# A change to a kernel

A Trainium2 kernel in raw Bass. Each change is traced through the code before it is run; then its result is given, and at the end why.

## The inputs

The reference program's inputs, by name, type and shape:

~~~text
x: float32 [12500, 32]
src: int32 [200000]
dst: int32 [200000]
edge_attr_32: float32 [200000, 32]
edge_attr_4: float32 [200000, 4]
L0_gnn_W1: float32 [32, 64]
L0_gnn_b1: float32 [64]
L0_gnn_W2: float32 [64, 256]
L0_gnn_b2: float32 [256]
L0_gnn_si_w0: float32 [8, 8]
L0_gnn_si_w1: float32 [8, 8]
L1_gnn_eps: float32 [1]
~~~

## The kernel

This version passes the check below. Parts that the changes do not touch are left out, as marked.

~~~python
from contextlib import ExitStack
import numpy as np
import concourse.bass as bass
from concourse import mybir
from concourse.alu_op_type import AluOpType as ALU
F32 = mybir.dt.float32
I32 = mybir.dt.int32
BF16 = mybir.dt.bfloat16
F16 = mybir.dt.float16
ACT = mybir.ActivationFunctionType
AX = mybir.AxisListType
P = 128
N_NODES, D = 12500, 32
N_EDGES, D_EDGE, D_MLP, MUL = 200000, 32, 64, 8
SLOTS = -(-N_NODES // P)
NODES = SLOTS * P
TILES = 8
GROUP = TILES * P
QUAD = TILES // 2 * P
SUBS = P // D_EDGE
SUB = GROUP // SUBS
GROUPS = 2 * -(-N_EDGES // (2 * GROUP))
EDGES = GROUPS * GROUP
PAIRS = GROUPS // 2
WIN = P
W_NUMEL = 4 * MUL * MUL
ALPHA = 0.25
C110 = 1.0 / float(np.sqrt(3.0))
SI_SCALE = 1.0 / float(np.sqrt(MUL))
EPS = 1e-5
TO_INTEGER = 1.5 * 2.0 ** 23
CHUNK = 16
CHUNKS = -(-SLOTS // CHUNK)
PARTS = 3
STEPS = [0, 16, 32, 48, 64, 80, 92, SLOTS]
BANK_SLOTS = 5
OUT_CHUNK = 3 * BANK_SLOTS
OUT_CHUNKS = -(-SLOTS // OUT_CHUNK)
SPLIT = PARTS * D
SPAN = 12
BANK = 512
SLOTS_BANK = -(-SLOTS // 3)
BANK_KEYS = SLOTS_BANK * SPAN
COUNTED = 3 * BANK_KEYS
GATHERED = 6
CTILES = 2 * TILES - GATHERED
SPREAD = CTILES * SPAN
FAR_COL, ANY_COL, BASE_COL, LO_COL = 2, 6, 7, 8
ROW = LO_COL + CTILES + CTILES % 2
PRE = 4
FIRST_PRE = 2
ONLINE = CTILES - PRE
SPOTS = (2, 2, 2, 2, 2, 2)
ROUNDS = 3 * PRE
KEYED = 4
AHEAD = 2
WINDOWS_AT = ONLINE // 2 - 1
ADD_AT = WINDOWS_AT + 2
TURN_AT = WINDOWS_AT - 1
HALVES = [(0, GATHERED // 2), (GATHERED // 2, GATHERED)]
def online_tiles(i):
    return range(CTILES) if isinstance(i, int) and i < FIRST_PRE else range(PRE, CTILES)
def online_before(i):
    if isinstance(i, int) and i < FIRST_PRE:
        return CTILES * i
    return ONLINE * i + FIRST_PRE * PRE
def piece(i, k):
    steps = len(online_tiles(i))
    return range(SLOTS * k // steps, SLOTS * (k + 1) // steps)
def build(nc, x, src, src_gathered, dst_gathered, src_counted, dst_counted, dst_groups, dst_tiles, edge_t, sh, w1, b1, w2, b2, si0, si1, eps, out):
    table_1 = nc.dram_tensor("table_1", (NODES, D), F32).ap()
    table_2 = nc.dram_tensor("table_2", (NODES, SPLIT), BF16).ap()
    pre_table = nc.dram_tensor("pre_table", (PAIRS, P, PRE * COUNTED), BF16).ap()
    group_table = nc.dram_tensor("group_table", (PAIRS * ROW,), I32).ap()
    ctx = ExitStack()
    with ctx:
        def sb(name, shape, dt=F32):
            return ctx.enter_context(nc.sbuf_tensor(name, shape, dt))
        def ps(name, shape):
            return ctx.enter_context(nc.psum_tensor(name, shape, F32))
        def sem(name):
            return ctx.enter_context(nc.semaphore(name))
        x_nm = sb("x_nm", [P, SLOTS, D])
        by_node = lambda ap: ap.rearrange("p (s d) -> p s d", d=D)
        space_nodes = sb("space_nodes", [P, 2 * SLOTS * D])
        space_edges = sb("space_edges", [P, max(CTILES * COUNTED // 2, 5120)])
        h_nm = by_node(space_nodes[:, 0:SLOTS * D])
        scratch = by_node(space_nodes[:, SLOTS * D:])
        counts = [space[:, 0:CTILES * COUNTED // 2].bitcast(BF16)
                  .rearrange("p (t s n) -> p t s n", t=CTILES, n=SPAN)
                  for space in (space_edges, space_nodes)]
        h_split = sb("h_split", [P, SLOTS, SPLIT], BF16)
        part = [h_split[:, :, n * D:(n + 1) * D] for n in range(PARTS)]
        staged = [space_nodes[:, u * PRE * COUNTED // 2:(u + 1) * PRE * COUNTED // 2].bitcast(BF16)
                  .rearrange("p (t n) -> p t n", t=PRE) for u in range(2)]
        taken_split = [0]
        def in_split(n):
            a = taken_split[0]
            taken_split[0] = a + n
            return h_split[:, :, :].rearrange("p s d -> p (s d)").bitcast(F32)[:, a:a + n]
        dst_g = h_split[0:PAIRS, :, :].rearrange("p s d -> p (s d)").bitcast(I32)[:, 0:2 * GROUP]\
            .rearrange("p (j e) -> p j e", j=2)
        stat = sb("stat", [P, 4, SLOTS])
# ... lines 104 to 141 left out
        def in_keys(*shape):
            a, n = taken[0], int(np.prod(shape))
            taken[0] = a + n
            dims = " ".join(f"d{k}" for k in range(len(shape)))
            sizes = {f"d{k}": v for k, v in enumerate(shape)}
            return space_keys[:, a:a + n].rearrange(f"p ({dims}) -> p {dims}", **sizes)
        counted_t = sb("counted_t", [SPLIT, SPREAD])
        counted_sb = [sb(f"counted_sb{u}", [SPREAD, SPLIT]) for u in range(2)]
        tile_iota = sb("tile_iota", [SPREAD, CTILES], I32)
        tile_below = sb("tile_below", [SPREAD, CTILES])
        tile_mask = sb("tile_mask", [SPREAD, CTILES])
        tile_node = sb("tile_node", [SPREAD, CTILES])
        node_in_tile = sb("node_in_tile", [SPREAD, 1])
        column = sb("column", [SPREAD, PAIRS])
        place = [sb(f"place{u}", [SPREAD, WIN]) for u in range(2)]
        z_split = [sb(f"z_split{u}", [P, GATHERED, SPLIT], BF16) for u in range(2)]
        z_fallback = sb("z_fallback", [P, CTILES, SPLIT], BF16)
        idx_fallback = sb("idx_fallback", [P, CTILES], I32)
        idx = [sb(f"idx{j}", [P, TILES], I32) for j in range(2)]
# ... lines 161 to 164 left out
        hid = [space_edges[:, q * QUAD:(q + 1) * QUAD] for q in range(2)]
        onehot = [sb(f"onehot{j}", [P, TILES, WIN]) for j in range(2)]
        msg = [in_keys(TILES, D) for j in range(2)]
        onehot_2 = [oh[:, :, :].rearrange("p t n -> p (t n)")[:, 0:GATHERED * WIN // 2].bitcast(BF16)
                    .rearrange("p (t n) -> p t n", n=WIN) for oh in onehot]
        distance = space_edges[:, 1024:2048].rearrange("p (t n) -> p t n", n=WIN)
        z_v = in_keys(2, 3, TILES // 2, MUL)
        z_s = in_keys(TILES, 2 * MUL)
        v_sh = in_keys(TILES, MUL, 3)
        products_a, products_bc = space_edges[:, 2048:3072], space_edges[:, 3072:5120]
        prod_a = [space_edges[:, 2048 + 512 * q:2560 + 512 * q]
                  .rearrange("p (t o i) -> p t o i", o=MUL, i=2 * MUL) for q in range(2)]
        prod_bc = [space_edges[:, 3072 + 1024 * q:4096 + 1024 * q]
                   .rearrange("p (t c o i) -> p t c o i", c=4, o=MUL, i=MUL) for q in range(2)]
        iota_key_i = h_split[:, :, :].rearrange("p s d -> p (s d)")[:, 4 * GROUP:4 * GROUP + 2 * COUNTED]\
            .bitcast(I32)
        key_tmp = [space_edges[:, 1024 + 1000 * n:1024 + 1000 * n + PAIRS * CTILES] for n in range(2)]
        sums = in_keys(TILES, 4, MUL)
        p_sh = in_keys(TILES, 3, MUL)
        far = sb("far", [P, CTILES])
        onehot_far = [in_split(TILES * WIN).rearrange("p (t n) -> p t n", n=WIN),
                      onehot[0][:, :, :].rearrange("p t n -> p (t n)")[:, GATHERED * WIN // 2:TILES * WIN]
                      .bitcast(BF16).rearrange("p (t n) -> p t n", n=WIN)]
        offset = space_nodes[:, PRE * COUNTED:PRE * COUNTED + PAIRS * CTILES]
        of_tile_sb = offset[0:SPREAD, :].rearrange("p (i t) -> p i t", t=CTILES)
        pre_part = [in_split(PRE * P // 2).bitcast(BF16).rearrange("p (t n) -> p t n", n=P) for u in range(2)]
        pre_key = [in_split(COUNTED // 2).bitcast(BF16) for t in range(PRE)]
        rows_of = [slice(SPLIT, P), slice(0, SPLIT)]
        acc_sb = sb("acc_sb", [P, NODES + WIN])
        acc = [acc_sb[rows_of[k], :] for k in range(2)]
        banks = [ps(f"banks{q}", [P, 3 * BANK]) for q in range(2)]
        w_ps = [b[:, 0:2 * BANK].rearrange("p (t n) -> p t n", n=W_NUMEL) for b in banks]
        ht_ps = [b[:, 2 * BANK:] for b in banks]
        hid_ps = [banks[1][q * D_MLP:(q + 1) * D_MLP, 2 * BANK:] for q in range(2)]
        counts_ps = [b[:, :].rearrange("p (b n) -> p b n", n=BANK) for b in banks]
        nm_ps = [counts_ps[c // 3 % 2][:, c % 3, :] for c in range(len(STEPS) - 1)]
        win_bank = ps("win_bank", [P, BANK])
        win_ps = win_bank[:, 0:WIN]
        counted_win_ps = win_bank[rows_of[1], WIN:2 * WIN]
        last_bank = ps("last_bank", [P, BANK])
        far_ps = [win_bank[rows_of[0], WIN:2 * WIN], win_ps[rows_of[1], :]]
        pre_ps = [banks[0][:, 2 * BANK:2 * BANK + BANK_KEYS], last_bank[:, 0:BANK_KEYS]]
        counted_ps = last_bank[0:SPLIT, 0:SPREAD]
        turned_ps = win_bank[0:SPREAD, 2 * WIN:2 * WIN + SPLIT]
        s_x = sem("s_x")
        s_weights = sem("s_weights")
        s_dst = sem("s_dst")
        s_group_out = sem("s_group_out")
        s_group_in = sem("s_group_in")
        s_si = sem("s_si")
        s_iota = sem("s_iota")
        s_iota_f = sem("s_iota_f")
        s_ident = sem("s_ident")
        s_zero = sem("s_zero")
        s_ones = sem("s_ones")
        s_lo_hi = sem("s_lo_hi")
        s_past = sem("s_past")
        s_w2 = sem("s_w2")
        s_inv = sem("s_inv")
        s_flags = sem("s_flags")
        s_eps = sem("s_eps")
        s_base = sem("s_base")
        s_tables = sem("s_tables")
        s_ln = sem("s_ln")
        s_sq = sem("s_sq")
        s_std = sem("s_std")
        s_h = sem("s_h")
        s_table = [sem("s_table1"), sem("s_table2")]
        s_ht = sem("s_ht")
        s_ht_sb = sem("s_ht_sb")
        s_si_mm = sem("s_si_mm")
        s_x1 = sem("s_x1")
        s_nm = [sem("s_nm1"), sem("s_nm2")]
        s_nm_add = [sem("s_nm_add1"), sem("s_nm_add2")]
        s_x3 = sem("s_x3")
        s_total = sem("s_total")
# ... lines 241 to 288 left out
        s_counts_out = sem("s_counts_out")
        s_counted = sem("s_counted")
        s_counted_t = sem("s_counted_t")
        s_turned = sem("s_turned")
        s_counted_sb = sem("s_counted_sb")
# ... lines 294 to 299 left out
        def _(sp):
# ... lines 301 to 315 left out
            def loads(g, i, j, first):
                if not first:
                    sp.wait_ge(s_z[0][j], 16 * TILES * i)
                sp.dma_start(idx[j][:, :], src[g, :, :]).then_inc(s_idx[0][j], 16)
                if not first:
                    sp.wait_ge(s_hid_mm, 2 * g - 2)
                sp.dma_start(edge_sb[j][:, :], edge_t[g, :, :]).then_inc(s_edge[j], 16)
                if not first:
                    sp.wait_ge(s_msg, g - 1)
                sp.dma_start(sh_sb[j][:, :, :], sh[g, :, :, :]).then_inc(s_sh[j], 16)
# ... lines 326 to 335 left out
            def pre_out(i, u):
                sp.wait_ge(s_pre_staged, ROUNDS * (i - FIRST_PRE + 1))
                sp.dma_start(pre_table[i, :, :], staged[u][:, :, :].rearrange("p t n -> p (t n)"))\
                  .then_inc(s_pre_out, 16)
# ... lines 340 to 356 left out
            for c, (a, b) in enumerate(zip(STEPS, STEPS[1:])):
                sp.wait_ge(s_split, c + 1)
                sp.dma_start(table_2.rearrange("(p s) d -> p s d", s=SLOTS)[:, a:b, :],
                             h_split[:, a:b, :]).then_inc(s_table[1], 16)
            def idx_in(i, u, gathers):
                sp.wait_ge(s_z[1][u], 16 * GATHERED * gathers)
                sp.dma_start(idx[u][:, 0:GATHERED], src_gathered[i, :, :]).then_inc(s_idx[1][u], 16)
            def pre_in(i, u):
                sp.wait_ge(s_counted, i - 1)
                sp.dma_start(counts[u][:, 0:PRE, :, :].rearrange("p t s n -> p (t s n)"),
                             pre_table[i, :, :]).then_inc(s_pre_in[u], 16)
# ... lines 368 to 382 left out
        def _(pool):
            pool.iota(iota_i[:, :], pattern=[[1, P]], base=0, channel_multiplier=0).then_inc(s_iota, 1)
            pool.iota(iota_key_i, pattern=[[1, COUNTED]], base=0, channel_multiplier=0)\
                .then_inc(s_iota, 1)
            pool.iota(tile_iota[:, :], pattern=[[-SPAN, CTILES]], base=0, channel_multiplier=1)\
                .then_inc(s_iota, 1)
            pool.memset(identity[:, :], 0.0).then_inc(s_ident, 1)
# ... lines 390 to 413 left out
            def gather(k, table_dram, z, i, j):
                pool.wait_ge(s_idx[k][j], 16 * (i + 1))
                pool.sem_inc(s_started, 1)
                for t in range(TILES):
                    pool.indirect_dma_start(
                        out=z[j][:, t, :], out_offset=None, in_=table_dram,
                        in_offset=bass.IndirectOffsetOnAxis(ap=idx[j][:, t:t + 1], axis=0),
                    ).then_inc(s_z[k][j], 16)
# ... lines 422 to 428 left out
            for c, (a, b) in enumerate(zip(STEPS, STEPS[1:])):
# ... lines 430 to 433 left out
                pool.tensor_tensor(part[2][:, a:b, :], scratch[:, a:b, :], part[1][:, a:b, :], ALU.subtract)\
                    .then_inc(s_split, 1)
            pool.wait_ge(s_table[1], 16 * (len(STEPS) - 1))
            def fallback(i):
                flag = pool.value_load(table[0:1, i, FAR_COL + 3:FAR_COL + 4], min_val=0, max_val=1)
                with pool.If(flag):
                    rows = pool.value_load(fallback_rows[0:1, bass.ds(i, 1)], min_val=0,
                                           max_val=16 * CTILES * PAIRS)
                    if not isinstance(i, int) or i >= 1:
                        pool.wait_ge(s_win[1], i)
                        pool.sem_inc(s_started, 1)
# ... lines 445 to 453 left out
            def gather_pair(n, u):
                pool.wait_ge(s_idx[1][u], 16 * (n + 1))
                pool.sem_inc(s_started, 1)
                for t in range(GATHERED):
                    pool.indirect_dma_start(
                        out=z_split[u][:, t, :], out_offset=None, in_=table_2,
                        in_offset=bass.IndirectOffsetOnAxis(ap=idx[u][:, t:t + 1], axis=0),
                    ).then_inc(s_z[1][u], 16)
# ... lines 462 to 473 left out
        def _(act):
            def norm(k):
                act.wait_ge(s_ln, 3 * k + 2)
                act.activation(scratch[:, :, :], h_nm[:, :, :], ACT.Square).then_inc(s_sq, 1)
                act.wait_ge(s_ln, 3 * k + 3)
                act.wait_ge(s_eps, 1)
                act.activation(stat[:, 2, :], stat[:, 1, :], ACT.Sqrt, bias=eps_ln[:, :],
                               scale=1.0 / D).then_inc(s_std, 1)
            norm(0)
            for n in range(-(-SLOTS // 4)):
                rows = min(4, SLOTS - 4 * n) * D
                act.wait_ge(s_ht, n + 1)
                if n >= 2:
                    act.wait_ge(s_si_mm, n - 1)
                act.activation(h_t[0:rows, n % 2, :], ht_ps[n % 2][0:rows, 0:P], ACT.Copy,
                               scale=SI_SCALE).then_inc(s_ht_sb, 1)
            act.wait_ge(s_weights, 16 * (SUBS + 4))
            act.wait_ge(s_ones, 2)
            def hidden(g, first):
                for q in range(2):
                    act.wait_ge(s_hid_mm, 2 * g + q + 1)
                    if not first:
                        act.wait_ge(s_w_mm, 2 * g + q - 1)
                    act.activation(hid[q][0:D_MLP, :], hid_ps[q], ACT.Relu,
                                   bias=b1_sb[:, :]).then_inc(s_hid, 1)
            def one_hot(g, j):
                if not (isinstance(g, int) and g == 0):
                    act.wait_ge(s_onehot[0], g)
                for t in range(TILES):
                    act.activation(distance[:, t, :], neg_iota[:, :], ACT.Abs, scale=-1.0,
                                   bias=neg_loc[:, bass.ds(g * TILES + t, 1)]).then_inc(s_distance, 1)
                if not isinstance(g, int) or g >= 2:
                    act.wait_ge(s_win[0], g - 1)
                act.wait_ge(s_distance, TILES * (g + 1))
                act.activation(onehot[j][:, :, :], distance[:, :, :], ACT.Relu, bias=1.0,
                               scale=-1.0).then_inc(s_onehot[0], 1)
            def scaled(g, i, j):
                act.wait_ge(s_z[0][j], 16 * TILES * (i + 1))
                act.wait_ge(s_sh[j], 16 * (i + 1))
                if not (isinstance(g, int) and g == 0):
                    act.wait_ge(s_prod, 2 * g)
                for t in range(TILES):
                    act.activation(z_v[:, t // 4, :, t % 4, :],
                                   z[j][:, t, 0:3 * MUL].rearrange("p (m i) -> p m i", m=3), ACT.Copy,
                                   scale=sh_sb[j][:, t, 0:1]).then_inc(s_scaled, 1)
            def staging(i, u, spot):
                first = sum(SPOTS[0:spot])
                for r in range(first, first + SPOTS[spot]):
                    act.wait_ge(s_pre_mm, ROUNDS * (i - FIRST_PRE) + r + 1)
                    if r == 0 and (not isinstance(i, int) or i >= FIRST_PRE + 2):
                        act.wait_ge(s_pre_out, 16 * (i - FIRST_PRE - 1))
                    t, b = divmod(r, 3)
                    act.activation(staged[u][:, t, b * BANK_KEYS:(b + 1) * BANK_KEYS],
                                   pre_ps[(ROUNDS * u + r) % 2], ACT.Copy).then_inc(s_pre_staged, 1)
            def group(i, u, j):
                pre = not isinstance(i, int) or i >= FIRST_PRE
                hidden(2 * i + j, False)
                if j == 0 and (not isinstance(i, int) or i - 1 >= FIRST_PRE):
                    staging(i - 1, 1 - u, 5)
                if j == 1 and pre:
                    staging(i, u, 2)
                one_hot(2 * i + j, j)
                if pre:
                    staging(i, u, 3 * j)
                    staging(i, u, 3 * j + 1)
                scaled(2 * i + j, i, j)
# ... lines 540 to 554 left out
            with act.Fori(3, PAIRS // 2) as n:
                for u in range(2):
                    for j in range(2):
                        group(2 * n + u, u, j)
            staging(PAIRS - 1, (PAIRS - 1) % 2, 5)
            steps = list(zip(STEPS, STEPS[1:]))
            def deviation(c):
                a, b = steps[c]
                act.wait_ge(s_var, c + 1)
                act.activation(stat[:, 2, a:b], stat[:, 1, a:b], ACT.Sqrt, bias=eps_ln[:, :],
                               scale=1.0 / D).then_inc(s_std, 1)
            def squares(c):
                a, b = steps[c]
                act.wait_ge(s_centered, c + 1)
                act.activation(scratch[:, a:b, :], h_nm[:, a:b, :], ACT.Square).then_inc(s_sq, 1)
            def high(c):
                a, b = steps[c]
                act.wait_ge(s_h, 1 + c + 1)
                act.activation(part[0][:, a:b, :], h_nm[:, a:b, :], ACT.Copy).then_inc(s_high, 1)
            def middle(c):
                a, b = steps[c]
                act.wait_ge(s_rest, c + 1)
                act.activation(part[1][:, a:b, :], scratch[:, a:b, :], ACT.Copy).then_inc(s_middle, 1)
            n_steps = len(steps)
            for c in range(n_steps + 2):
                if 0 <= c - 1 < n_steps:
                    deviation(c - 1)
                if 0 <= c - 2:
                    middle(c - 2)
                if c < n_steps:
                    squares(c)
                if 0 <= c - 1 < n_steps:
                    high(c - 1)
            def counted_out(i):
                act.wait_ge(s_counted, i - 1)
                if not isinstance(i, int) or i >= 3:
                    act.wait_ge(s_turned, i - 2)
                act.activation(counted_t[:, :], counted_ps, ACT.Copy).then_inc(s_counted_t, 1)
            def turned_out(i, u):
                act.wait_ge(s_turned, i - 1)
                if not isinstance(i, int) or i >= 4:
                    act.wait_ge(s_counted_win, i - 3)
                act.activation(counted_sb[u][:, :], turned_ps, ACT.Copy).then_inc(s_counted_sb, 1)
            def counts_out(i, u):
                old = not isinstance(i, int) or i >= 2
                if old:
                    counted_out(i)
                for k, t in enumerate(online_tiles(i)):
                    if k == TURN_AT + 1 and old:
                        turned_out(i, u)
                    act.wait_ge(s_counts_mm, online_before(i) + k + 1)
                    act.activation(
                        counts[u][:, t, :, :].rearrange("p (b s) n -> p b (s n)", b=3),
                        counts_ps[(online_before(i if isinstance(i, int) else FIRST_PRE + u) + k) % 2][:, :, 0:BANK_KEYS],
                        ACT.Copy).then_inc(s_counts_out, 1)
            act.wait_ge(s_w_mm, 2 * GROUPS)
            act.wait_ge(s_onehot[0], GROUPS)
            counts_out(0, 0)
            act.wait_ge(s_x3, n_steps)
            act.wait_ge(s_split, n_steps)
            for i in range(1, 4):
                counts_out(i, i % 2)
            with act.Fori(2, PAIRS // 2) as n:
                for u in range(2):
                    counts_out(2 * n + u, u)
            for u in range(2):
                counted_out(PAIRS + u)
                turned_out(PAIRS + u, u)
        @block.tensor
        def _(pe):
            def far_sums(k, i, j, rows, group):
                flag = pe.value_load(table[0:1, i, FAR_COL + 2 * k + j:FAR_COL + 2 * k + j + 1],
                                     min_val=0, max_val=1)
                with pe.If(flag):
                    done = pe.value_load(far_rounds[k][0:1, bass.ds(group, 1)], min_val=0,
                                         max_val=GROUPS * SLOTS)
                    if k == 1 and j == 1:
                        gathered = pe.value_load(fallback_rows[0:1, bass.ds(i, 1)], min_val=0,
                                                 max_val=16 * CTILES * PAIRS)
                        pe.wait_ge(s_fallback_z, gathered + 16 * CTILES)
                        pe.sem_inc(s_far_done, 1)
                    with pe.Fori(0, SLOTS) as w:
                        pe.wait_ge(s_far_onehot[k], done + w + 1)
                        pe.wait_ge(s_far_acc[k], done + w + 1)
                        tiles = TILES if k == 0 else CTILES if j else GATHERED
                        for t in range(tiles):
                            mm = pe.matmul(far_ps[k], rows[:, t, :], onehot_far[k][:, t, :],
                                           start=(t == 0), stop=(t == tiles - 1))
                        mm.then_inc(s_far_win[k], 1)
                    pe.wait_ge(s_far_acc[k], done + SLOTS + 1)
                    pe.sem_inc(s_far_done, 1)
            def window_sums(k, rows, onehot):
                tiles = GATHERED if k else TILES
                for t in range(tiles):
                    mm = pe.matmul(win_ps[rows_of[k], :], rows[:, t, :], onehot[:, t, :],
                                   start=(t == 0), stop=(t == tiles - 1))
                mm.then_inc(s_win[k], 1)
            def to_node_major():
                for c, (a, b) in enumerate(zip(STEPS, STEPS[1:])):
                    if c >= 6:
                        pe.wait_ge(s_nm_add[0], c - 5)
                    for s in range(a, b):
                        mm = pe.transpose(nm_ps[c][:, (s - a) * D:(s - a + 1) * D], acc[0][:, s:NODES:SLOTS],
                                          identity[rows_of[0], rows_of[0]])
                    mm.then_inc(s_nm[0], 1)
            def parts_to_node_major():
                for c in range(OUT_CHUNKS):
                    if c >= 2:
                        pe.wait_ge(s_nm_add[1], c - 1)
                    for s in range(c * OUT_CHUNK, min((c + 1) * OUT_CHUNK, SLOTS)):
                        b, n = divmod(s % OUT_CHUNK, BANK_SLOTS)
                        mm = pe.transpose(counts_ps[c % 2][:, b, n * SPLIT:(n + 1) * SPLIT],
                                          acc[1][:, s:NODES:SLOTS], identity[rows_of[1], rows_of[1]])
                    mm.then_inc(s_nm[1], 1)
            pe.wait_ge(s_ident, 2)
            pe.wait_ge(s_h, 1)
            pe.wait_ge(s_si, 16 * (P // MUL))
            n_fours = -(-SLOTS // 4)
            def self_product(n):
                rows = min(4, SLOTS - 4 * n) * D
                c = n // 4
                nm = w_ps[c % 2][:, 0:2, :].rearrange("p a d -> p (a d)")
                pe.wait_ge(s_ht_sb, n + 1)
                if n % 4 == 0 and c >= 2:
                    pe.wait_ge(s_x1, c - 1)
                pe.matmul(nm[:, (n % 4) * P:(n % 4) * P + rows], h_t[0:rows, n % 2, :],
                          si_sb[0:rows, 0:rows], start=True, stop=True).then_inc(s_si_mm, 1)
# ... lines 682 to 693 left out
            def hidden(g, i, j, first):
                pe.wait_ge(s_edge[j], 16 * (i + 1))
                for q in range(2):
                    if first:
                        pe.wait_ge(s_ht_sb, n_fours)
                    else:
                        pe.wait_ge(s_hid, 2 * g + q - 1)
                    for b in range(2):
                        mm = pe.matmul(hid_ps[q][:, b * SUB:(b + 1) * SUB],
                                       w1_sb[:, 2 * q + b, :], edge_sb[j][:, :], start=True, stop=True)
                    mm.then_inc(s_hid_mm, 1)
            def pre_counts(i, u, spot):
                first = sum(SPOTS[0:spot])
                for r in range(first, first + SPOTS[spot]):
                    t, b = divmod(r, 3)
                    pe.wait_ge(s_pre_keyed, (PRE + 1) * (i - FIRST_PRE) + t + 2)
                    if not (isinstance(i, int) and i == FIRST_PRE and r < 2):
                        pe.wait_ge(s_pre_staged, ROUNDS * (i - FIRST_PRE) + r - 1)
                    pe.matmul(pre_ps[(ROUNDS * u + r) % 2], pre_part[u][:, t, :],
                              pre_key[t][:, b * BANK_KEYS:(b + 1) * BANK_KEYS],
                              start=True, stop=True).then_inc(s_pre_mm, 1)
            def weights(i, u, j, first):
                g = 2 * i + j
                for q in range(2):
                    if q == 1 and (not isinstance(i, int) or i >= FIRST_PRE):
                        pre_counts(i, u, 3 * j)
                    pe.wait_ge(s_hid, 2 * g + q + 1)
# ... lines 721 to 724 left out
                    for t in range(4):
                        mm = pe.matmul(w_ps[q][:, t, :], hid[q][:, t * P:(t + 1) * P], w2_sb[:, :],
                                       start=True, stop=True)
                    mm.then_inc(s_w_mm, 1)
            def trip(i, u):
                pre = not isinstance(i, int) or i >= FIRST_PRE
                for j in range(2):
                    g = 2 * i + j
                    weights(i, u, j, isinstance(i, int) and g == 0)
                    if not (isinstance(i, int) and g == GROUPS - 1):
                        hidden(g + 1, i + j, 1 - j, False)
                    if pre:
                        pre_counts(i, u, 3 * j + 1)
                    if not (isinstance(i, int) and g == 0):
                        pe.wait_ge(s_msg, g)
                        pe.wait_ge(s_onehot[0], g)
                        far_sums(0, i if j else i - 1, 1 - j, msg[1 - j], g - 1)
                        if not (isinstance(i, int) and g == 1):
                            pe.wait_ge(s_acc[0], g - 1)
                        window_sums(0, msg[1 - j], onehot[1 - j])
                    if pre:
                        pre_counts(i, u, 3 * j + 2)
            hidden(0, 0, 0, True)
            pe.wait_ge(s_tables, 4)
            for i in range(4):
                trip(i, i % 2)
            with pe.Fori(2, PAIRS // 2 - 1) as n:
                for u in range(2):
                    trip(2 * n + u, u)
            for i in (PAIRS - 2, PAIRS - 1):
                trip(i, i % 2)
            pe.wait_ge(s_msg, GROUPS)
            pe.wait_ge(s_onehot[0], GROUPS)
            far_sums(0, PAIRS - 1, 1, msg[1], GROUPS - 1)
            pe.wait_ge(s_acc[0], GROUPS - 1)
            window_sums(0, msg[1], onehot[1])
            pe.wait_ge(s_acc[0], GROUPS)
            pe.wait_ge(s_pre_staged, ROUNDS * (PAIRS - FIRST_PRE))
            to_node_major()
            def counted_sums(i, u, k):
                if k == 0:
                    pe.wait_ge(s_counts_out, online_before(i))
                    if isinstance(i, int):
                        if i - 1 >= FIRST_PRE:
                            pe.wait_ge(s_pre_in[1 - u], 16 * ((i - 1) // 2))
                    elif u == 0:
                        pe.wait_ge(s_pre_in[1], 8 * i - 16)
                    else:
                        pe.wait_ge(s_pre_in[0], 8 * i - 8)
                    if not isinstance(i, int) or i >= 2:
                        pe.wait_ge(s_counted_t, i - 1)
                for s in piece(i, k):
                    mm = pe.matmul(counted_ps.rearrange("d (t n) -> d t n", n=SPAN), h_split[:, s, :],
                                   counts[1 - u][:, :, s, :],
                                   start=(s == 0), stop=(s == SLOTS - 1))
                if k == len(online_tiles(i)) - 1:
                    mm.then_inc(s_counted, 1)
            def turned(i):
                pe.wait_ge(s_counted_t, i - 1)
                pe.wait_ge(s_acc[1], i)
                if not isinstance(i, int) or i >= 3:
                    pe.wait_ge(s_counted_acc, i - 2)
                pe.transpose(turned_ps, counted_t[:, :], identity[0:SPLIT, 0:SPLIT]).then_inc(s_turned, 1)
            def counted_window(i, u):
                pe.wait_ge(s_counted_sb, i - 1)
                pe.wait_ge(s_place, i - 1)
                pe.matmul(counted_win_ps, counted_sb[u][:, :], place[u][:, :], start=True, stop=True)\
                  .then_inc(s_counted_win, 1)
            def second_layer(i, n, u):
                phase = online_before(i if isinstance(i, int) else FIRST_PRE + u)
                for k in range(len(online_tiles(i))):
                    tile, b4 = online_before(i) + k, (phase + k) % KEYED
                    if k == 0:
                        flag = pe.value_load(table[0:1, i, ANY_COL:ANY_COL + 1], min_val=0, max_val=1)
                    pe.wait_ge(s_keyed, 2 * (tile + 1))
                    if not (isinstance(i, int) and tile < 2):
                        pe.wait_ge(s_counts_out, tile - 1)
                    for b in range(3):
                        mm = pe.matmul(counts_ps[(phase + k) % 2][:, b, 0:BANK_KEYS], is_part[b4][:, :],
                                       is_key[b4][:, b * BANK_KEYS:(b + 1) * BANK_KEYS],
                                       start=True, stop=True)
                    mm.then_inc(s_counts_mm, 1)
                    if not isinstance(i, int) or i >= 1:
                        counted_sums(i, u, k)
                    if k == TURN_AT and (not isinstance(i, int) or i >= 2):
                        turned(i)
                    if k == WINDOWS_AT:
                        pe.wait_ge(s_z[1][u], 16 * GATHERED * (n + 1))
                        pe.wait_ge(s_onehot[1], len(HALVES) * (i + 1))
                        if not isinstance(i, int) or i >= 1:
                            pe.wait_ge(s_acc[1], i)
                        if not isinstance(i, int) or i >= 3:
                            pe.wait_ge(s_counted_acc, i - 2)
                        if not isinstance(i, int) or i >= 2:
                            pe.wait_ge(s_counted_sb, i - 1)
                        with pe.If(flag):
                            far_sums(1, i, 0, z_split[u], 2 * i)
                            far_sums(1, i, 1, z_fallback, 2 * i + 1)
                        window_sums(1, z_split[u], onehot_2[u])
                        if not isinstance(i, int) or i >= 2:
                            counted_window(i, u)
            pe.wait_ge(s_nm_add[0], len(STEPS) - 1)
            pe.wait_ge(s_hid, 2 * GROUPS)
            pe.wait_ge(s_split, len(STEPS) - 1)
            for i in range(4):
                second_layer(i, i // 2, i % 2)
            with pe.Fori(2, PAIRS // 2) as n:
                for u in range(2):
                    second_layer(2 * n + u, n, u)
            for k in range(ONLINE):
                counted_sums(PAIRS, 0, k)
            turned(PAIRS)
            pe.wait_ge(s_counted_acc, PAIRS - 2)
            counted_window(PAIRS, 0)
            pe.wait_ge(s_counted_acc, PAIRS - 1)
            pe.wait_ge(s_counted_t, PAIRS)
            pe.transpose(turned_ps, counted_t[:, :], identity[0:SPLIT, 0:SPLIT]).then_inc(s_turned, 1)
            counted_window(PAIRS + 1, 1)
            pe.wait_ge(s_counted_acc, PAIRS)
            parts_to_node_major()
        @block.vector
        def _(dve):
            def norm(k):
                dve.tensor_reduce(stat[:, 0, :], x_nm[:, :, :], AX.X, ALU.add).then_inc(s_ln, 1)
                dve.wait_ge(s_ln, 3 * k + 1)
                dve.scalar_tensor_tensor(
                    out=h_nm[:, :, :], in0=stat[:, 0, :].unsqueeze(2).broadcast_to([P, SLOTS, D]),
                    scalar=-1.0 / D, in1=x_nm[:, :, :], op0=ALU.mult, op1=ALU.add).then_inc(s_ln, 1)
                dve.wait_ge(s_sq, k + 1)
                dve.tensor_reduce(stat[:, 1, :], scratch[:, :, :], AX.X, ALU.add).then_inc(s_ln, 1)
                dve.wait_ge(s_std, k + 1)
                dve.reciprocal(stat[:, 3, :], stat[:, 2, :]).then_inc(s_inv, 1)
                dve.wait_ge(s_inv, k + 1)
                dve.scalar_tensor_tensor(
                    out=h_nm[:, :, :], in0=h_nm[:, :, :], scalar=0.0,
                    in1=stat[:, 3, :].unsqueeze(2).broadcast_to([P, SLOTS, D]),
                    op0=ALU.max, op1=ALU.mult).then_inc(s_h, 1)
            for k in range(2):
                dve.sem_inc(s_far_acc[k], 1)
                dve.sem_inc(s_far_win[k], 1)
            dve.memset(eps_ln[:, :], EPS).then_inc(s_eps, 1)
            dve.memset(ones_row[:, :], 1.0).then_inc(s_eps, 1)
            for q in range(2):
# ... lines 868 to 876 left out
            dve.wait_ge(s_lo_hi, 2)
            dve.scalar_tensor_tensor(out=past[:, :], in0=lo_hi[:, :, 1], scalar=float(-WIN),
                                     in1=lo_hi[:, :, 0], op0=ALU.add, op1=ALU.subtract)\
               .then_inc(s_past, 1)
# ... lines 881 to 900 left out
            dve.scalar_tensor_tensor(out=tile_past[:, CTILES:CTILES + 1], in0=counted_lo_hi[:, 1, :],
                                     scalar=float(SPAN - WIN), in1=counted_lo_hi[:, 0, :],
                                     op0=ALU.add, op1=ALU.subtract).then_inc(s_past, 1)
            dve.wait_ge(s_past, 2)
            dve.tensor_reduce(tile_past[:, CTILES + 1:], tile_past[:, 0:CTILES + 1], AX.X, ALU.max)\
               .then_inc(s_past, 1)
            dve.wait_ge(s_past, 3)
            dve.tensor_scalar(base_flag[:, FAR_COL + 3:FAR_COL + 4], tile_past[:, CTILES + 1:], float(SPAN),
                              None, ALU.is_ge).then_inc(s_base, 1)
            dve.wait_ge(s_base, 6)
# ... lines 911 to 960 left out
            def far_windows(k, i, j, group):
                flag = dve.value_load(table[0:1, i, FAR_COL + 2 * k + j:FAR_COL + 2 * k + j + 1],
                                      min_val=0, max_val=1)
                with dve.If(flag):
# ... lines 965 to 967 left out
                    away = far[:, 0:tiles]
                    if k == 1 and j == 1:
                        nodes = dst_c[:, bass.ds(i * CTILES, CTILES)]
                        dve.tensor_scalar(away, key[:, bass.ds(i * CTILES, CTILES)], -1.0, None,
                                          ALU.is_le).then_inc(s_far_dst[k], 1)
                    else:
                        at = i if k else group
                        nodes = dst_i[:, bass.ds(at * tiles, tiles)]
                        dve.tensor_scalar(away, neg_loc[:, bass.ds(at * tiles, tiles)],
                                          float(-WIN), None, ALU.is_le).then_inc(s_far_dst[k], 1)
                    dve.drain()
                    dve.scalar_tensor_tensor(out=away, in0=nodes, scalar=1.0,
# ... lines 980 to 982 left out
                    with dve.Fori(0, SLOTS) as w:
                        dve.drain()
                        dve.wait_ge(s_far_win[k], done + w + 1)
                        dve.tensor_tensor(
                            onehot_far[k][:, 0:tiles, :],
                            neg_iota[:, :].unsqueeze(1).broadcast_to([P, tiles, WIN]),
                            away.unsqueeze(2).broadcast_to([P, tiles, WIN]),
                            ALU.is_equal).then_inc(s_far_onehot[k], 1)
                        dve.drain()
                        dve.tensor_scalar(away, away, float(WIN), None, ALU.add)
                        dve.wait_ge(s_far_win[k], done + w + 2)
                        window = acc[k][:, bass.ds(w * WIN, WIN)]
                        dve.tensor_tensor(window, window, far_ps[k], ALU.add)\
                           .then_inc(s_far_acc[k], 1)
                    dve.wait_ge(s_far_acc[k], done + SLOTS + 1)
                    dve.sem_inc(s_far_done, 1)
            def accumulate(k, i, j, done, group, first):
                if not first:
                    dve.wait_ge(s_acc[k], done)
                far_windows(k, i, j, group)
                base = dve.value_load(table[0:1, i, j:j + 1], min_val=0, max_val=NODES - 1)
                def add():
                    dve.wait_ge(s_win[k], done + 1)
                    window = acc[k][:, bass.ds(base, WIN)]
                    dve.tensor_tensor(window, window, win_ps[rows_of[k], :], ALU.add)\
                       .then_inc(s_acc[k], 1)
                return add
            def messages(g, i, j, first):
                out_m, zz, s = msg[j], z[j], sh_sb[j]
# ... lines 1012 to 1051 left out
                if not first:
                    dve.wait_ge(s_p_sh, g)
                    dve.wait_ge(s_msg, g)
                if not isinstance(g, int) or g >= 2:
                    dve.wait_ge(s_win[0], g - 1)
                dve.wait_ge(s_prod_bc, 4 * (g + 1))
# ... lines 1058 to 1061 left out
                dve.tensor_reduce(out_m[:, :, 3 * MUL:],
                                  products_a.rearrange("p (t o i) -> p t o i", o=MUL, i=2 * MUL),
                                  AX.X, ALU.add).then_inc(s_sum_a, 1)
                add = None if isinstance(g, int) and g == 0 else \
                    accumulate(0, i if j else i - 1, 1 - j, g - 1, g - 1, isinstance(g, int) and g == 1)
                dve.wait_ge(s_sum_bc, g + 1)
                dve.tensor_tensor(
# ... lines 1069 to 1080 left out
            def columns():
                dve.tensor_scalar(tile_below[:, :], tile_iota[:, :], float(SPAN), None, ALU.is_lt)
                dve.drain()
                dve.scalar_tensor_tensor(out=tile_mask[:, :], in0=tile_iota[:, :], scalar=0.0,
                                         in1=tile_below[:, :], op0=ALU.is_ge, op1=ALU.mult)
                dve.drain()
                dve.tensor_tensor(tile_node[:, :], tile_iota[:, :], tile_mask[:, :], ALU.mult)
                dve.tensor_tensor(of_tile_sb[:, :, :], table[0:SPREAD, :, LO_COL:LO_COL + CTILES],
                                  tile_mask[:, :].unsqueeze(1).broadcast_to([SPREAD, PAIRS, CTILES]), ALU.mult)
                dve.drain()
                dve.tensor_reduce(node_in_tile[:, :], tile_node[:, :], AX.X, ALU.add)
                dve.tensor_reduce(column[:, :], of_tile_sb[:, :, :], AX.X, ALU.add)
                dve.drain()
                dve.scalar_tensor_tensor(out=column[:, :], in0=column[:, :], scalar=node_in_tile[:, :],
                                         in1=table[0:SPREAD, :, BASE_COL], op0=ALU.add, op1=ALU.subtract)\
                   .then_inc(s_column, 1)
            def key_steps(g):
                dve.wait_ge(s_keys, 2 * g)
                if g == 0:
# ... lines 1100 to 1103 left out
                    dve.wait_ge(s_keys, 1)
                    dve.scalar_tensor_tensor(out=keys, in0=keys, scalar=float(SPAN), in1=offset,
                                             op0=ALU.mult, op1=ALU.add).then_inc(s_keys, 1)
                if g == 1:
                    dve.scalar_tensor_tensor(out=keys, in0=offset, scalar=float(SPAN + 1), in1=keys,
                                             op0=ALU.is_lt, op1=ALU.mult).then_inc(s_keys, 1)
                    dve.wait_ge(s_keys, 3)
# ... lines 1111 to 1114 left out
                if g == 2:
                    dve.scalar_tensor_tensor(out=keys, in0=offset, scalar=float(WIN), in1=keys,
                                             op0=ALU.is_lt, op1=ALU.mult).then_inc(s_keys, 1)
                    dve.wait_ge(s_keys, 5)
                    dve.tensor_scalar(keys, keys, -1.0, None, ALU.add).then_inc(s_keys, 1)
            dve.wait_ge(s_source, 1)
            def pre_keyed(i, u, half):
                starts = [min(s for s in range(6) if sum(SPOTS[0:s + 1]) > 3 * t) for t in range(PRE)]
                if half == 0:
                    if not isinstance(i, int) or i >= FIRST_PRE + 2:
                        dve.wait_ge(s_pre_mm, ROUNDS * (i - FIRST_PRE - 1))
                    dve.tensor_tensor(
# ... lines 1127 to 1129 left out
                for t in range(PRE):
                    if (starts[t] >= 2) == bool(half):
                        if not isinstance(i, int) or i >= FIRST_PRE + 1:
                            dve.wait_ge(s_pre_mm, ROUNDS * (i - FIRST_PRE - 1) + 3 * (t + 1))
                        dve.tensor_scalar(pre_key[t], iota_key[:, :], key[:, bass.ds(i * CTILES + t, 1)],
# ... lines 1135 to 1150 left out
            def add_parts():
                for c in range(OUT_CHUNKS):
# ... lines 1153 to 1159 left out
                    for n in pieces:
                        m = min(BANK_SLOTS, b - a - n)
                        dve.tensor_reduce(
                            total[:, n:n + m, :],
                            counts_ps[c % 2][:, n // BANK_SLOTS, 0:m * SPLIT]
                            .rearrange("p (s r d) -> p s d r", r=PARTS, d=D),
                            AX.X, ALU.add).then_inc(s_total, 1)
                    dve.wait_ge(s_total, 3 * c + len(pieces))
                    dve.tensor_tensor(x_nm[:, a:b, :], x_nm[:, a:b, :], total[:, 0:b - a, :], ALU.add)\
                       .then_inc(s_nm_add[1], 1)
            steps = list(zip(STEPS, STEPS[1:]))
            n_steps = len(steps)
            def add_nm(c):
                a, b = steps[c]
                dve.wait_ge(s_nm[0], c + 1)
                nm = nm_ps[c][:, 0:(b - a) * D].rearrange("p (s d) -> p s d", d=D)
                dve.tensor_tensor(x_nm[:, a:b, :], x_nm[:, a:b, :], nm, ALU.add).then_inc(s_nm_add[0], 1)
            def mean(c):
                a, b = steps[c]
                dve.wait_ge(s_nm_add[0], c + 1)
                dve.tensor_reduce(stat[:, 0, a:b], x_nm[:, a:b, :], AX.X, ALU.add).then_inc(s_mean, 1)
            def center(c):
                a, b = steps[c]
                dve.wait_ge(s_mean, c + 1)
                dve.scalar_tensor_tensor(
                    out=h_nm[:, a:b, :], in0=stat[:, 0, a:b].unsqueeze(2).broadcast_to([P, b - a, D]),
                    scalar=-1.0 / D, in1=x_nm[:, a:b, :], op0=ALU.mult, op1=ALU.add).then_inc(s_centered, 1)
            def variance(c):
                a, b = steps[c]
                dve.wait_ge(s_sq, 1 + c + 1)
                dve.tensor_reduce(stat[:, 1, a:b], scratch[:, a:b, :], AX.X, ALU.add).then_inc(s_var, 1)
            def inverse(c):
                a, b = steps[c]
                dve.wait_ge(s_std, 1 + c + 1)
                dve.reciprocal(stat[:, 3, a:b], stat[:, 2, a:b]).then_inc(s_inv, 1)
            def scaled(c):
                a, b = steps[c]
                dve.wait_ge(s_inv, 1 + c + 1)
                dve.scalar_tensor_tensor(
                    out=h_nm[:, a:b, :], in0=h_nm[:, a:b, :], scalar=0.0,
                    in1=stat[:, 3, a:b].unsqueeze(2).broadcast_to([P, b - a, D]),
                    op0=ALU.max, op1=ALU.mult).then_inc(s_h, 1)
            def residual(c):
                a, b = steps[c]
                dve.wait_ge(s_h, 1 + c + 1)
                dve.scalar_tensor_tensor(
                    out=x_nm[:, a:b, :], in0=h_nm[:, a:b, :], scalar=one_plus_eps[:, :],
                    in1=x_nm[:, a:b, :], op0=ALU.mult, op1=ALU.add).then_inc(s_x3, 1)
# ... lines 1208 to 1229 left out
            def one_hot(i, u, q):
                a, b = HALVES[q]
                if isinstance(i, int) and i == 0:
                    dve.wait_ge(s_tables, 5)
                if q == 0 and not isinstance(i, int):
                    dve.wait_ge(s_win[1], i - 1)
                dve.tensor_tensor(
                    onehot_2[u][:, a:b, :],
                    neg_iota[:, :].unsqueeze(1).broadcast_to([P, b - a, WIN]),
                    neg_loc[:, bass.ds(i * GATHERED + a, b - a)].unsqueeze(2).broadcast_to([P, b - a, WIN]),
                    ALU.is_equal).then_inc(s_onehot[1], 1)
            def keyed(i, u, k):
                tiles = online_tiles(i)
                if k >= len(tiles):
                    i, u, k = i + 1, 1 - u, k - len(tiles)
                phase = online_before(i if isinstance(i, int) else FIRST_PRE + u)
                tile, b4, column_of = online_before(i) + k, (phase + k) % KEYED, CTILES * i + online_tiles(i)[k]
                if not (isinstance(i, int) and tile < KEYED):
                    dve.wait_ge(s_counts_mm, tile - KEYED + 1)
                dve.tensor_scalar(is_part[b4][:, :], iota_part[:, :], src_part[:, bass.ds(column_of, 1)],
                                  None, ALU.is_equal).then_inc(s_keyed, 1)
                dve.tensor_scalar(is_key[b4], iota_key[:, :], key[:, bass.ds(column_of, 1)],
                                  None, ALU.is_equal).then_inc(s_keyed, 1)
            def place_counted(i, u):
                if not isinstance(i, int) or i >= 4:
                    dve.wait_ge(s_counted_win, i - 3)
                dve.tensor_scalar(place[u][:, :], iota_part[0:SPREAD, :],
                                  column[:, bass.ds(i - 2, 1)], None, ALU.is_equal).then_inc(s_place, 1)
            def add_gathered(i, base):
                dve.wait_ge(s_win[1], i + 1)
                window = acc[1][:, bass.ds(base, WIN)]
                dve.tensor_tensor(window, window, win_ps[rows_of[1], :], ALU.add).then_inc(s_acc[1], 1)
            def add_counted(i, base):
                dve.wait_ge(s_counted_win, i - 1)
                window = acc[1][:, bass.ds(base, WIN)]
                dve.tensor_tensor(window, window, counted_win_ps, ALU.add).then_inc(s_counted_acc, 1)
            def base_of(i, j):
                return dve.value_load(table[0:1, i, j:j + 1], min_val=0, max_val=NODES - 1)
            def second_layer(i, u):
                old = not isinstance(i, int) or i >= 2
                for t in range(len(online_tiles(i))):
                    keyed(i, u, t + AHEAD)
                    if isinstance(i, int) and i == 0 and t < n_steps:
                        residual(t)
                    if t < len(HALVES):
                        one_hot(i, u, t)
                    if t == 0 and old:
                        place_counted(i, u)
                    if t == WINDOWS_AT + 1:
                        with dve.If(flag):
                            if not isinstance(i, int) or i >= 3:
                                dve.wait_ge(s_counted_acc, i - 2)
                            if not isinstance(i, int) or i >= 1:
                                dve.wait_ge(s_acc[1], i)
                            far_windows(1, i, 0, 2 * i)
                            far_windows(1, i, 1, 2 * i + 1)
                    if t == ADD_AT:
                        if not isinstance(i, int) or i >= 3:
                            dve.wait_ge(s_counted_acc, i - 2)
                        if old:
                            dve.wait_ge(s_counted_win, i - 1)
                        add_gathered(i, gathered_base)
                        if old:
                            dve.wait_ge(s_acc[1], i + 1)
                            add_counted(i, counted_base)
                    if t == 0:
                        flag = dve.value_load(table[0:1, i, ANY_COL:ANY_COL + 1], min_val=0, max_val=1)
                    if t == ADD_AT - 2:
                        gathered_base = base_of(i, 0)
                    if t == ADD_AT - 1 and old:
                        counted_base = base_of(i - 2, BASE_COL)
# ... lines 1301 to 1318 left out
FEATURES = np.concatenate([MUL + np.arange(3 * MUL).reshape(MUL, 3).T.ravel(), np.arange(MUL)])
def weight_order():
    cols = np.arange(W_NUMEL).reshape(4, MUL, MUL)
    w_000, w_011, w_101, w_110 = (c.T for c in cols)
    return np.concatenate([np.concatenate([w_000, w_110], axis=1).ravel(), w_011.ravel(), w_101.ravel()])
def kernel(x, src, dst, edge_attr_32, edge_attr_4, L0_gnn_W1, L0_gnn_b1, L0_gnn_W2, L0_gnn_b2,
# ... lines 1325 to 1327 left out
    def padded(a, n, value=0):
        a = np.asarray(a)
        out = np.full((n,) + a.shape[1:], value, a.dtype)
        out[:a.shape[0]] = a
        return out
    order = weight_order()
    src_p, dst_p = padded(src, EDGES), padded(dst, EDGES, N_NODES)
    def counted(a):
        return a.reshape(PAIRS, 2 * TILES, P)[:, GATHERED:].transpose(2, 0, 1).reshape(P, PAIRS * CTILES)
    def gathered(a):
        return a.reshape(PAIRS, 2 * GROUP)[:, 0:GATHERED * P].reshape(PAIRS, P, GATHERED)
# ... lines 1339 to 1360 left out
    for name, a in arrays.items():
        a = np.ascontiguousarray(a)
        ins[f"in_{name}"] = a
        args.append(nc.dram_tensor(f"in_{name}", a.shape, mybir.dt.from_np(a.dtype),
                                   kind="ExternalInput").ap())
    args.append(nc.dram_tensor("out_nodes", (P, SLOTS, D), F32, kind="ExternalOutput").ap())
# ... lines 1367 to 1373 left out
~~~

## The check

Each version is built for the chip and then run in the instruction-level simulator with its race detector on. The run must end, and the outputs must be finite and agree with the reference within bounds. A version can fail by a data race, a semaphore race, a deadlock, NaN or inf, wrong values, a read of memory that it has not written, or a refusal by the build. The simulator fills memory that was never written with NaN and refuses most reads of bytes that still belong to an earlier tile.

## Change 1, to the kernel above

~~~diff
--- before.py
+++ after.py
@@ -65,8 +65,8 @@
         return CTILES * i
     return ONLINE * i + FIRST_PRE * PRE
 def piece(i, k):
-    steps = len(online_tiles(i))
-    return range(SLOTS * k // steps, SLOTS * (k + 1) // steps)
+    steps = len(online_tiles(i)) - 1
+    return range(SLOTS * (k - 1) // steps, SLOTS * k // steps)
 def build(nc, x, src, src_gathered, dst_gathered, src_counted, dst_counted, dst_groups, dst_tiles, edge_t, sh, w1, b1, w2, b2, si0, si1, eps, out):
     table_1 = nc.dram_tensor("table_1", (NODES, D), F32).ap()
     table_2 = nc.dram_tensor("table_2", (NODES, SPLIT), BF16).ap()
@@ -762,7 +762,7 @@
             pe.wait_ge(s_pre_staged, ROUNDS * (PAIRS - FIRST_PRE))
             to_node_major()
             def counted_sums(i, u, k):
-                if k == 0:
+                if k == 1:
                     pe.wait_ge(s_counts_out, online_before(i))
                     if isinstance(i, int):
                         if i - 1 >= FIRST_PRE:
@@ -804,7 +804,7 @@
                                        is_key[b4][:, b * BANK_KEYS:(b + 1) * BANK_KEYS],
                                        start=True, stop=True)
                     mm.then_inc(s_counts_mm, 1)
-                    if not isinstance(i, int) or i >= 1:
+                    if k >= 1 and (not isinstance(i, int) or i >= 1):
                         counted_sums(i, u, k)
                     if k == TURN_AT and (not isinstance(i, int) or i >= 2):
                         turned(i)
@@ -831,7 +831,7 @@
             with pe.Fori(2, PAIRS // 2) as n:
                 for u in range(2):
                     second_layer(2 * n + u, n, u)
-            for k in range(ONLINE):
+            for k in range(1, ONLINE):
                 counted_sums(PAIRS, 0, k)
             turned(PAIRS)
             pe.wait_ge(s_counted_acc, PAIRS - 2)
~~~

### Trace

1. The diff in order.
 - `piece`: the divisor becomes `len(online_tiles(i)) - 1` and the range shifts to `k - 1`; this picks the slots `s` of `h_split` and `counts[1 - u]`.
 - `counted_sums`: the block of waits on `s_counts_out`, `s_pre_in` and `s_counted_t` moves from k == 0 to k == 1.
 - `second_layer`: `counted_sums` is called only for k >= 1.
 - Tail: `range(ONLINE)` becomes `range(1, ONLINE)` for i = PAIRS.
 No buffer, bank or operand is new. `counted_ps` stays in `last_bank`.

2. Constants: SLOTS = 98, GROUPS = 196, PAIRS = 98, CTILES = 10, PRE = 4, ONLINE = 6, TURN_AT = 1, WINDOWS_AT = 2, ADD_AT = 4.

3. Do the pieces still cover every slot once? For i >= 2, or symbolic, steps = 5. k = 1 gives 0..18, k = 2 19..38, k = 3 39..57, k = 4 58..77, k = 5 78..97. For i = 1, steps = 9: k = 1 gives 0..9 and k = 9 ends at 98. k = 0 would give a negative range, but neither caller passes k = 0 any more. All 98 slots are covered.

4. Does the accumulation group open and close properly? `start=(s == 0)` falls in k = 1 and `stop` in the last k. `if k == len(online_tiles(i)) - 1` still fires at k = 5 (9 for i = 1) with a non-empty piece, so `mm` is bound and `s_counted` rises once per trip. The matmuls between pieces go to `counts_ps` (`banks`) and `win_bank`. The Trainium skill says a starting matmul clears written bits over its own 2 KiB bank, so `last_bank` keeps its partial sum.

5. Is `counted_ps` overwritten before ScalarE copies it? Trip i's first piece waits `s_counted_t >= i - 1`, the count that `counted_out(i)` makes (`counted_out(2)` makes 1). At i = 2 that is 1, at i = 50 it is 49, at i = 98 it is 97 from `counted_out(98)`. For i = 1 nothing is pending, since `s_pre_staged` was awaited before `to_node_major`. The wait stands before the first write, now at k = 1.

6. Are the counts read after they are written? Trip 1 waits `s_counts_out >= 10`, all of trip 0. Trip 2 waits 20. A symbolic trip waits 6i + 8. At k = 1 the loop's own wait `tile - 1` is already that number. The `s_pre_in` waits stay in the same block: i = 98 asks `s_pre_in[1] >= 16 * 48`, one per odd pair 3..97. All reads of `counts[1 - u]` follow them.

7. Did anything at k = 0 or at k = 1's counting matmuls lean on the moved waits? Those matmuls read `is_part` and `is_key` under `s_keyed`, and write `counts_ps` under `s_counts_out >= tile - 1`. ScalarE then writes `counts[u]`; that buffer's old readers are the sums of trip i - 1, and ScalarE waits for them itself in `counted_out(i)`: `act.wait_ge(s_counted, i - 1)`. The DMA in `pre_in` has the same wait. No ordering came only from the early position.

8. Can `turned(i)` now deadlock? It comes at k = 1 just after the first piece and needs `s_counted_t >= i - 1`, `s_acc[1] >= i` and `s_counted_acc >= i - 2`. `counted_out(i)` is the first work of ScalarE's trip i and needs `s_counted >= i - 1` (end of PE trip i - 1) and `s_turned >= i - 2` (`turned(i - 1)`). VectorE adds trip i - 1 at t = 4, after the PE's k = 2 of that trip; its t = 5 (t = 9 for i = 2) then keys trip i's k = 1. Every source lies earlier than its waiter.

9. The tail: k = 1..5 with i = 98 waits `s_counts_out >= 596`, ScalarE's total through trip 97, and `s_counted_t >= 97`. `s_counted` then becomes 98, and `counted_out(99)` waits exactly 98. The final `pe.wait_ge(s_counted_t, PAIRS)` is therefore met.

10. Can one of the moved semaphores run past its value? `s_pre_in[u]` rises again only after `s_counted` shows the sums over that buffer complete, and `s_counted_t` only after the next `s_counted`. Each wait still has one meeting increment. The printed callers of `piece` are all in `counted_sums`; the omitted lines are not guessed at.

11. Weighing: no fault was found. The riskiest access is the first `counted_ps` matmul at k = 1 over the bank ScalarE copies; `pe.wait_ge(s_counted_t, i - 1)` before it closes it. The tensor work is moved one tile later with coverage and counts intact, so a pass is forecast.

Verdict before the run: it passes the check (chance of passing: 95 in 100).

### Result

The version passed the check. It also gave the right result on a Trainium2 chip.

## Why change 1 passed

A near version failed with a data race:

~~~text
PsumBankConflict: PSUM bank conflict (core 0): PE WRITE(last_bank) and the earlier Activation READ(last_bank) both use PSUM bank 7, partitions 0-31, and nothing orders them: the earlier instruction is Activation instruction #4952 and engine PE is only synchronized with Activation instructions through #4951.
Prior Instruction I-2204 : ACT Activation wait:S[s_counted]>=1 out=[dt.float32@counted_t_set:[[120, 96], [1, 120]]] in=[dt.float32@last_bank_set:[[512, 96], [1, 120]], 0, 1, 0] func=ActivationFunctionType.Copy  update:S[s_counted_t]++1
[cut]
~~~

From that version to this one (the hunks that bear on the fault; 4 others are left out):

~~~diff
--- before.py
+++ after.py
@@ -66,6 +66,6 @@
     return ONLINE * i + FIRST_PRE * PRE
 def piece(i, k):
-    steps = len(online_tiles(i))
-    return range(SLOTS * k // steps, SLOTS * (k + 1) // steps)
+    steps = len(online_tiles(i)) - 1
+    return range(SLOTS * (k - 1) // steps, SLOTS * k // steps)
 def build(nc, x, src, src_gathered, dst_gathered, src_counted, dst_counted, dst_groups, dst_tiles, edge_t, sh, w1, b1, w2, b2, si0, si1, eps, out):
     table_1 = nc.dram_tensor("table_1", (NODES, D), F32).ap()
@@ -205,5 +205,5 @@
         far_ps = [win_bank[rows_of[0], WIN:2 * WIN], win_ps[rows_of[1], :]]
         pre_ps = [banks[0][:, 2 * BANK:2 * BANK + BANK_KEYS], last_bank[:, 0:BANK_KEYS]]
-        counted_ps = [last_bank[0:SPLIT, u * WIN:u * WIN + SPREAD] for u in range(2)]
+        counted_ps = last_bank[0:SPLIT, 0:SPREAD]
         turned_ps = win_bank[0:SPREAD, 2 * WIN:2 * WIN + SPLIT]
         s_x = sem("s_x")
@@ -763,5 +763,5 @@
             to_node_major()
             def counted_sums(i, u, k):
-                if k == 0:
+                if k == 1:
                     pe.wait_ge(s_counts_out, online_before(i))
                     if isinstance(i, int):
@@ -772,8 +772,8 @@
                     else:
                         pe.wait_ge(s_pre_in[0], 8 * i - 8)
-                    if not isinstance(i, int) or i >= 3:
-                        pe.wait_ge(s_counted_t, i - 2)
+                    if not isinstance(i, int) or i >= 2:
+                        pe.wait_ge(s_counted_t, i - 1)
                 for s in piece(i, k):
-                    mm = pe.matmul(counted_ps[1 - u].rearrange("d (t n) -> d t n", n=SPAN), h_split[:, s, :],
+                    mm = pe.matmul(counted_ps.rearrange("d (t n) -> d t n", n=SPAN), h_split[:, s, :],
                                    counts[1 - u][:, :, s, :],
                                    start=(s == 0), stop=(s == SLOTS - 1))
@@ -805,5 +805,5 @@
                                        start=True, stop=True)
                     mm.then_inc(s_counts_mm, 1)
-                    if not isinstance(i, int) or i >= 1:
+                    if k >= 1 and (not isinstance(i, int) or i >= 1):
                         counted_sums(i, u, k)
                     if k == TURN_AT and (not isinstance(i, int) or i >= 2):
~~~

The place most easily broken is `counted_ps`, a single region of `last_bank` that TensorE fills for trip i while ScalarE must still copy trip i - 1's sums out of it. In `counted_sums` the wait `pe.wait_ge(s_counted_t, i - 1)` now stands under `if k == 1:`, and the first matmul with `start=(s == 0)` is also at k == 1, because `piece` gives k = 1 the range from 0. So for i = 2 the PE holds until the copy waiting on `s_counted` >= 1 has raised `s_counted_t` to 1.

The near version had two column ranges, `u * WIN`, in the same bank and waited only `pe.wait_ge(s_counted_t, i - 2)`, from i >= 3. Its message names the Activation copy with `wait:S[s_counted]>=1` reading `last_bank`, and a PE write that nothing orders after it; the PE was synchronized only through the instruction before. The write is likely the first piece of trip 2, which had no such wait. Different columns did not help: the Trainium skill's PSUM page says two engines collide by bank and 32-partition quadrant, not by address.

The rest holds too: k = 1..5 covers slots 0 to 97 once, and `s_counted` still rises once per trip.

The trace in hindsight. The forecast was right. Step 5 decided it: the wait for `i - 1` stands before the first write of the bank. Step 3 gave the coverage, and step 8 the absence of a cycle. Recounted: the five pieces 0..18, 19..38, 39..57, 58..77, 78..97; 10 and 20 for trips 1 and 2; 6i + 8, thus 596 at i = 98; 48 odd pairs from 3 to 97 against a wait for 16 * 48.

The pass settles the doubts on the bank's order and on `turned(i)`.

To carry over. When an accumulation in a PSUM bank is started later or its buffers are merged, check that the wait for the other engine's copy stands before the first matmul into that bank, counting any column of the same bank and quadrant as shared.
